# A change to a kernel

A Trainium2 kernel in raw Bass. Each change is traced through the code before it is run; then its result is given, and at the end why.

## The inputs

From the reference program:

~~~python
kernel_name = 'mk_conv_seq_d2_conv_nchw64_r4_22c021'
~~~

The reference program's inputs, by name, type and shape:

~~~text
x: float32 [8, 16, 64, 64]
L0_conv_ln_w: float32 [16]
L0_conv_ln_b: float32 [16]
L0_conv_dw_w: float32 [16, 1, 3, 3]
L0_conv_dw_b: float32 [16]
L0_conv_eca_w1: float32 [1, 1, 3]
L0_conv_eca_w2: float32 [1, 1, 3]
L0_conv_eca_w3: float32 [1, 1, 3]
L0_conv_eca_wc: float32 [1, 3, 3]
L0_conv_wq: float32 [16, 16]
L0_conv_wk: float32 [16, 16]
L0_conv_wv: float32 [16, 16]
L0_conv_down_w: float32 [8, 1, 2, 2]
L0_conv_down_b: float32 [8]
L0_conv_sa_w: float32 [1, 16]
L0_conv_sa_b: float32 [1]
L0_conv_po_w: float32 [16, 16]
L0_conv_po_b: float32 [16]
L1_conv_w_off: float32 [27, 16, 3, 3]
L1_conv_b_off: float32 [27]
L1_conv_w: float32 [16, 16, 3, 3]
L1_conv_b: float32 [16]
L1_conv_gamma: float32 [16]
L1_conv_beta: float32 [16]
~~~

## The kernel

This version passes the check below. Parts that the changes do not touch are left out, as marked.

~~~python
from contextlib import ExitStack
import numpy as np
import concourse.bass as bass
from concourse import mybir
F32 = mybir.dt.float32
BF16 = mybir.dt.bfloat16
ALU = mybir.AluOpType
ACT = mybir.ActivationFunctionType
AX = mybir.AxisListType
B, C, H, W = 8, 16, 64, 64
HW = H * W
P = B * C
WS = 8
NWR = H // WS
CS = C // 2
SCALE = CS ** -0.5
SHIFT = WS // 2
HE = H + SHIFT
K1 = WS * WS
K2 = (WS // 2) ** 2
CH = 512
NCH = HW // CH
RPC = CH // W
KK = 9
OC = 3 * KK
PAIRS = B // 2
BR = 4
NR = 2 * BR + 1
TOP = BR + 1
NBLK = -(-H // NR)
IR = TOP + NBLK * NR
LN_EPS, BN_EPS = 1e-6, 1e-5
FOLD = 27
AHEAD = NCH
_WCOLS = [("wq", C), ("wk", C), ("wv", C), ("po", C), ("sa", 1), ("woff", KK * OC), ("w", KK * C),
          ("ln_w", 1), ("ln_b", 1), ("dw_b", 1), ("po_b", 1), ("dw", KK), ("down", 4), ("down_b", 1),
          ("b", 1), ("gamma", 1), ("beta", 1)]
_RCOLS = [("w1", 3), ("w2", 3), ("w3", 3), ("wc", 9), ("sa_b", 1)]
_CCOLS = [("ident", P), ("eps_ln", 1), ("eps_bn", 1), ("bmask", B), ("bmod", PAIRS), ("h0", B), ("h1", B), ("ec", C), ("wide", 2 * P - B), ("spread", 4 * P), ("bmt", P), ("osum", P),
          ("negx", 1), ("kxadd", 1), ("xg", CH), ("jrel", NR),
          ("jabs", NBLK * NR), ("yabs", H * KK)]
def _columns(spec):
    at, out = 0, {}
    for name, n in spec:
        out[name] = (at, at + n)
        at += n
    return out, at
WCOL, NWC = _columns(_WCOLS)
RCOL, NRC = _columns(_RCOLS)
CCOL, NCC = _columns(_CCOLS)
def constants():
    c = np.zeros((P, NCC), np.float32)
    def put(name, a):
        c[:a.shape[0], CCOL[name][0]:CCOL[name][1]] = a.reshape(a.shape[0], -1)
# ... lines 55 to 71 left out
    put("jrel", np.tile(np.arange(NR) - float(BR), (P, 1)))
    put("jabs", np.tile(np.arange(NBLK * NR) * 1.0, (P, 1)))
    y, k = np.meshgrid(np.arange(H), np.arange(KK), indexing="ij")
    put("yabs", np.tile((y + k // 3 - 1.0).reshape(1, -1), (P, 1)))
# ... lines 76 to 83 left out
def build(nc, x, wpack, rpack, boff, consts, selc, out):
    ctx = ExitStack()
    with ctx:
        def sb(name, shape, dt=F32):
            return ctx.enter_context(nc.sbuf_tensor(name, shape, dt))
        def sem(name):
            return ctx.enter_context(nc.semaphore(name))
        px_dram = nc.dram_tensor("px_scratch", (B, 3, KK, HW), BF16, kind="Internal").ap()
# ... lines 92 to 98 left out
        MEAN, WQ, WK, WV, PO, SA = range(6)
# ... lines 100 to 102 left out
        rs = two[:, 0, CH:CH + HW // C]
        small = sb("small", [P, 64])
        ecab = sb("ecab", [B, 128])
        flag = sb("flag", [1, 1], mybir.dt.int32)
        def cutter(name, n):
            region, at = sb(name, [P, n]), [0]
            def cut(k):
                if k is None:
                    at[0] = 0
                    return None
                at[0] += k
                assert at[0] <= n, (name, at[0], n)
                return region[:, at[0] - k:at[0]]
            return cut
# ... lines 117 to 142 left out
        on = cut2(2 * P).rearrange("p (u k) -> p u k", u=2)
# ... lines 144 to 149 left out
        py = x0t[:, 0:H * PAIRS * KK]
        ab = x0t[:, H * PAIRS * KK:H * PAIRS * KK + 2 * KK * W].rearrange("p (u k) -> p u k", u=2)
        x0 = x0t[:, :]
        PS = ctx.enter_context(nc.psum_tensor("PS", [P, 8, 512], F32))
        def w_(name):
            return wr[:, WCOL[name][0]:WCOL[name][1]]
        def r_(name):
            return rp[:, RCOL[name][0]:RCOL[name][1]]
        def c_(name, parts=P):
            return cst[0:parts, CCOL[name][0]:CCOL[name][1]]
        def grid(flat, c):
            return flat.rearrange("p (r c) -> p r c", c=c)
# ... lines 162 to 170 left out
        def mid(ap, n):
            return ap.unsqueeze(1).to_broadcast([ap.shape[0], n, ap.shape[1]])
        def end(ap, n):
            return ap.unsqueeze(len(ap.shape)).to_broadcast(list(ap.shape) + [n])
        def done(n, per=1):
            return (n + 3) * per
        def free(n, per=1):
            return (n + 1) * per
# ... lines 179 to 201 left out
        px_in, px_ready, row_out, fold_ready = sem("px_in"), sem("px_ready"), sem("row_out"), sem("fold_ready")
        is_ready, im_ready, im_out = sem("is_ready"), sem("im_ready"), sem("im_out")
        ad_ready, aa_ready, ar_ready, aw_ready = sem("ad_ready"), sem("aa_ready"), sem("ar_ready"), sem("aw_ready")
        bc_ready, ab_ready, wt_ready, t_ready = sem("bc_ready"), sem("ab_ready"), sem("wt_ready"), sem("t_ready")
        u_ready, os_ready = sem("u_ready"), sem("os_ready")
        off_max, off_row, off_step, flag_ready = sem("off_max"), sem("off_row"), sem("off_step"), sem("flag_ready")
        abs_ready, part_ready = sem("abs_ready"), sem("part_ready")
        ob_ready, ot2_ready, z_ready, bn_step = sem("ob_ready"), sem("ot2_ready"), sem("z_ready"), sem("bn_step")
        bn_sum, bn_mean, bn_sq, bn_var, bn_std, bn_aff = [sem("bn_" + n) for n in "sum mean sq var std aff".split()]
        f_ready, r_ready, stored = sem("f_ready"), sem("r_ready"), sem("stored")
        def branches(eng, streams, passes):
            eng.wait_ge(flag_ready, 1)
            large = eng.value_load(flag[0:1, 0:1], min_val=0, max_val=1)
            with eng.If(large == 0):
                streams()
                eng.nop()
            with eng.Else():
                with eng.Fori(0, PAIRS) as g:
                    with eng.Fori(0, NBLK) as band:
                        passes(g * NBLK + band, g, band)
                eng.nop()
        def stream(eng, pair):
            def chunks(f):
                f(0, 0)
                with eng.Fori(0, (NCH - 2) // 2) as i:
                    f(2 * i + 1, 1)
                    f(2 * i + 2, 0)
                f(NCH - 1, 1)
            with eng.Fori(0, PAIRS - 1) as g:
                pair(g, False, chunks)
            pair(PAIRS - 1, True, chunks)
        block = ctx.enter_context(nc.Block())
        LAST = 2
# ... lines 235 to 249 left out
                sp.wait_ge(xs_in, 64 * (j + 1))
                sp.sem_inc(xs_ready, 1)
            sp.sem_inc(px_done, 2)
            with sp.Fori(0, NCH // 2) as step:
                i = step * 2
                for u in range(2):
                    n = i + u
                    sp.wait_ge(lo_ready, done(n))
                    for b in range(B):
                        row, h = OC * (b % PAIRS) + KK, b // PAIRS
                        sp.dma_start(px_dram[b, :, :, bass.ds(n * CH, CH)].rearrange("s k c -> k s c"),
                                     spl[row:row + KK, u, :, h * CH:(h + 1) * CH]).then_inc(px_stored[u], 16)
                    sp.wait_ge(px_stored[u], 16 * B * (step + 1))
                    sp.sem_inc(px_done, 1)
            def load_px(count, g, first, n):
                for h in range(2):
                    sp.dma_start(sx[3 * KK * h:3 * KK * (h + 1), bass.ds(first, n)],
                                 px_dram[bass.ds(g + h * PAIRS, 1), :, :, bass.ds(first, n)].rearrange("b s k c -> (b s k) c")).then_inc(px_in, 16)
                sp.wait_ge(px_in, 32 * count + 32)
                sp.sem_inc(px_ready, 1)
            def all_px():
                with sp.Fori(0, NCH) as c:
                    load_px(c, 0, c * CH, CH)
                def next_px(g):
                    with sp.Fori(0, NCH) as c:
                        sp.wait_ge(bc_ready, done(g * H + c * RPC + RPC - 1))
                        load_px((g + 1) * NCH + c, g + 1, c * CH, CH)
                with sp.Fori(0, PAIRS - 1) as g:
                    next_px(g)
            def pass_px(p, g, band):
                sp.wait_ge(bc_ready, p * H + LAST)
                load_px(p, g, 0, HW)
            branches(sp, all_px, pass_px)
            with sp.Fori(0, 4) as n:
                sp.wait_ge(r_ready, n + 1)
                sp.dma_start(out.rearrange("b c h w -> (b c) (h w)")[:, bass.ds(n * 1024, 1024)],
                             z[:, bass.ds(n * 1024, 1024)]).then_inc(stored, 16)
            sp.wait_ge(stored, 64)
        @block.gpsimd
        def _(pool):
            pool.memset(v0, 0.0).then_inc(pads_ready, 1)
            pool.memset(xp[:, :], 0.0).then_inc(pads_ready, 1)
            pool.wait_ge(ln_ready, done(NCH - 1))
            pool.tensor_copy(xe3[:, H:HE, 0:W], xe3[:, 0:SHIFT, 0:W]).then_inc(ext_ready, 1)
            pool.wait_ge(ext_ready, 1)
            pool.tensor_copy(xe3[:, :, W:HE], xe3[:, :, 0:SHIFT]).then_inc(ext_ready, 1)
            pool.sem_inc(staged, 4)
            pool.wait_ge(k_out, done(NCH - 1))
            pool.wait_ge(q_out, done(NCH - 1))
            pool.wait_ge(v_out, done(NCH - 1))
            pool.wait_ge(down_step, 8 * NCH)
            with pool.Fori(0, 32 // 2) as step:
                i = step * 2
                for u in range(2):
                    n = i + u
                    pool.wait_ge(vt_ready, free(n))
                    pool.sem_inc(pool_turn, 1)
                    pool.tensor_tensor(
                        kb[:, u].rearrange("p w (b k) -> p w b k", b=B),
                        kw[:, bass.ds(n * 2 * K1, 2 * K1)].rearrange("p (w k) -> p w k", w=2).unsqueeze(2).to_broadcast([P, 2, B, K1]),
                        mid(c_("h0"), 2).unsqueeze(3).to_broadcast([P, 2, B, K1]), ALU.mult).then_inc(staged, 1)
                    pool.tensor_tensor(
                        kvb[:, u].rearrange("p w t (b k) -> p (w t) b k", b=B),
                        kv[:, bass.ds(n * 4 * K2, 4 * K2)].rearrange("p (w k) -> p w k", w=4).unsqueeze(2).to_broadcast([P, 4, B, K2]),
                        mid(c_("h1"), 4).unsqueeze(3).to_broadcast([P, 4, B, K2]), ALU.mult).then_inc(staged, 1)
            pool.wait_ge(ye_out, done(31))
            pool.tensor_copy(ye3[:, 0:SHIFT, SHIFT:HE], ye3[:, H:HE, SHIFT:HE]).then_inc(yext_ready, 1)
            pool.wait_ge(yext_ready, 1)
            pool.tensor_copy(ye3[:, 0:H, 0:SHIFT], ye3[:, 0:H, W:HE]).then_inc(yext_ready, 1)
            pool.sem_inc(gx_ready, 2)
            with pool.Fori(0, NCH // 2) as step:
                for u in range(2):
                    n = 2 * step + u
                    pool.wait_ge(sg_ready, done(n))
                    pool.sem_inc(pool_turn, 1)
                    pool.tensor_tensor(two[:, u, CH:], two[:, u, CH:], x1[:, bass.ds(n * CH, CH)], ALU.mult).then_inc(gx_ready, 1)
            pool.sem_inc(rest_ready, 2)
            pool.memset(wt, 0.0).then_inc(zeros_ready, 1)
            with pool.Fori(0, NCH // 2) as step:
                i = step * 2
                for u in range(2):
                    n = i + u
                    pool.wait_ge(hi_ready, done(n))
                    pool.wait_ge(lo_ready, n + 2)
                    pool.sem_inc(pool_turn, 1)
                    pool.tensor_tensor(rest, two[0:PAIRS * OC, u, :], spl[0:PAIRS * OC, u, 0, :], ALU.subtract).then_inc(rest_ready, 1)
            pool.wait_ge(om_ready, done(NCH - 1, 2))
            pool.memset(img4[:, 0:TOP], 0.0).then_inc(zeros_ready, 1)
            pool.memset(img4[:, TOP + H:IR], 0.0).then_inc(zeros_ready, 1)
            pool.sem_inc(ad_ready, 2)
            pool.sem_inc(aw_ready, 2)
            pool.sem_inc(fold_ready, 2)
            pool.wait_ge(tr_ready, done(NCH - 1))
            pool.wait_ge(py_out, done(NCH - 1, 2))
            pool.wait_ge(mk_out, done(NCH - 1, 2))
            def stage(g, yc, u, h):
                pool.tensor_tensor(
                    two[:, u, :].rearrange("p (r h c) -> p r h c", h=2, c=W)[:, :, h, :],
                    xp3[:, bass.ds(RPC * yc + 1, RPC), 1:1 + W],
                    c_("bmask")[:, bass.ds(g + h * PAIRS, 1)].unsqueeze(2).to_broadcast([P, RPC, W]),
                    ALU.mult).then_inc(is_ready, 1)
            def difference(g, yc, rows_of_band):
                rows = bass.ds(RPC * yc, RPC)
                pool.tensor_tensor(
                    aw4[:, rows],
                    py4[:, rows, bass.ds(g, 1), :].rearrange("p r g k -> p (r g) k").unsqueeze(3).to_broadcast([P, RPC, KK, NR]),
                    mid(rows_of_band, RPC).unsqueeze(2).to_broadcast([P, RPC, KK, NR]), ALU.subtract).then_inc(ad_ready, 1)
            def modulate(n, g, yc):
                rows = bass.ds(RPC * yc, RPC)
                pool.wait_ge(ar_ready, done(n))
                pool.sem_inc(pool_turn, 1)
                pool.tensor_tensor(
                    aw4[:, rows], aw4[:, rows],
                    mk4[:, rows, bass.ds(g, 1), :].rearrange("p r g k -> p (r g) k").unsqueeze(3).to_broadcast([P, RPC, KK, NR]),
                    ALU.mult).then_inc(aw_ready, 1)
            def tables_ahead():
                pool.wait_ge(zeros_ready, 3)
                difference(0, 0, c_("jrel"))
                modulate(0, 0, 0)
                def pair(g, last, chunks):
                    def chunk(c, u, end=False):
                        s = g * NCH + c
                        for r in range(RPC):
                            pool.wait_ge(u_ready, done(s * RPC + r))
                            pool.sem_inc(pool_turn, 1)
                            pool.tensor_tensor(uu[:, r % 4, FOLD:2 * FOLD, :], uu[:, r % 4, FOLD:2 * FOLD, :],
                                               uu[:, r % 4, 0:FOLD, :], ALU.add).then_inc(fold_ready, 1)
                            if r == 0 and not last:
                                pool.wait_ge(bc_ready, done(s * RPC))
                                pool.sem_inc(pool_turn, 1)
                            if r in (1, 2) and not last:
                                stage(g + 1, c, u, r - 1)
                            nxt = (g + 1, 0) if end else (g, c + 1)
                            if r == 0 and not (last and end):
                                difference(*nxt, c_("jrel"))
                            if r == 6 and not (last and end):
                                modulate(s + 1, *nxt)
                    chunks(lambda c, u: chunk(c, u, isinstance(c, int) and c == NCH - 1))
                stream(pool, pair)
            def tables(p, g, band):
                pool.wait_ge(zeros_ready, 3)
                for yc in range(NCH):
                    pool.wait_ge(im_ready, free(NCH + p * NCH + yc))
                    pool.sem_inc(pool_turn, 1)
                    for h in range(2):
                        stage(g, yc, yc % 2, h)
                pool.wait_ge(abs_ready, 1)
                pool.wait_ge(u_ready, p * H + LAST)
                pool.sem_inc(pool_turn, 1)
                for yc in range(NCH):
                    difference(g, yc, c_("jabs")[:, bass.ds(band * NR, NR)])
                for yc in range(NCH):
                    modulate(p * NCH + yc, g, yc)
            branches(pool, tables_ahead, tables)
        @block.vector
        def _(dve):
            v = nc.vector
            for s, n in ((xc_ready, 2), (xn_ready, 2),
                         (max_ready, 4), (sub_ready, 4), (sum_ready, 4), (rcp_ready, 2), (on_ready, 4),
                         (yc_ready, 2), (tt_ready, 2), (xl_ready, 2), (om_out, 4),
                         (is_ready, 4), (mid_ready, 2), (lo_ready, 2), (u_ready, 2), (os_ready, 2), (ob_ready, 4)):
                dve.sem_inc(s, n)
            dve.wait_ge(w_in, 80)
            bm = c_("bmask")
            v.tensor_scalar(bd[:, MEAN, :].rearrange("p (b c) -> p b c", b=B), end(bm, C), 1.0 / C, None, ALU.mult).then_inc(bd_ready, 1)
            for slot, name in ((WQ, "wq"), (WK, "wk"), (WV, "wv"), (PO, "po")):
                v.tensor_tensor(bd[:, slot, :].rearrange("p (b c) -> p b c", b=B), mid(w_(name), B), end(bm, C), ALU.mult).then_inc(bd_ready, 1)
            v.tensor_scalar(bd[:, SA, :].rearrange("p (b c) -> p b c", b=B), end(bm, C), w_("sa"), None, ALU.mult).then_inc(bd_ready, 1)
            for h in range(2):
                part = slice(64 * h, 64 * (h + 1))
                v.tensor_tensor(
                    woff[part, 0:3].rearrange("p t (b k) -> p t b k", b=PAIRS),
                    w_("woff")[part, 3 * h * OC:3 * (h + 1) * OC].rearrange("p (t k) -> p t k", k=OC).unsqueeze(2).to_broadcast([64, 3, PAIRS, OC]),
                    mid(c_("bmod")[part], 3).unsqueeze(3).to_broadcast([64, 3, PAIRS, OC]), ALU.mult).then_inc(bd_ready, 1)
            v.tensor_tensor(
                woff[:, 3:6].rearrange("p t (b k) -> p t b k", b=PAIRS),
                w_("woff")[:, 6 * OC:9 * OC].rearrange("p (t k) -> p t k", k=OC).unsqueeze(2).to_broadcast([P, 3, PAIRS, OC]),
                mid(c_("bmod"), 3).unsqueeze(3).to_broadcast([P, 3, PAIRS, OC]), ALU.mult).then_inc(bd_ready, 1)
            v.tensor_copy(selb[:, :, :].rearrange("p k m -> p (k m)"), two[0:2 * 3 * KK, :, :].rearrange("p a b -> p (a b)")[:, 0:KK * P]).then_inc(bd_ready, 1)
            v.tensor_scalar(bcol[:, :], bcol[:, :], c_("kxadd", PAIRS * OC), None, ALU.add).then_inc(bd_ready, 1)
            v.memset(ecab[:, :], 0.0).then_inc(bd_ready, 1)
            dve.wait_ge(bd_ready, 12)
            def deviations(n, u):
                rows = bass.ds(n * RPC, RPC)
                dve.wait_ge(mu_ready, done(n))
                v.tensor_tensor(xe3[:, rows, 0:W], x03[:, rows, :], grid(PS[:, u, :], W), ALU.subtract).then_inc(xc_ready, 1)
            def normalise(n, u):
                rows = bass.ds(n * RPC, RPC)
                dve.wait_ge(rb_ready, done(n))
                v.tensor_tensor(xe3[:, rows, 0:W], xe3[:, rows, 0:W], grid(PS[:, u, :], W), ALU.mult).then_inc(xn_ready, 1)
            with dve.Fori(0, NCH // 2) as step:
                for u in range(2):
                    deviations(2 * step + u, u)
            dve.wait_ge(std_ready, 1)
            v.reciprocal(rs, rs).then_inc(rstd_ready, 1)
            dve.wait_ge(sq_ready, done(NCH - 1))
            with dve.Fori(0, NCH // 2) as step:
                for u in range(2):
                    normalise(2 * step + u, u)
            def halve(n):
                dve.wait_ge(v_out, done(n))
                dve.wait_ge(k_out, done(n))
                for tap in range(4):
                    for t, src in enumerate((kw, vw)):
                        o = kv4[:, bass.ds(NWR * n, NWR), t, :].rearrange("p w (r s) -> p w r s", r=4)
                        s4 = src[:, bass.ds(n * CH, CH)].rearrange("p (w r a s b) -> p a b w r s", r=4, a=2, s=4, b=2)[:, tap // 2, tap % 2]
                        if tap == 0:
                            ins = v.tensor_scalar(o, s4, w_("down")[:, 0:1], w_("down_b") if t == 0 else 0.0, ALU.mult, ALU.add)
                        else:
                            dve.wait_ge(down_step, 8 * n + 2 * tap - 1 + t)
                            ins = v.scalar_tensor_tensor(o, s4, w_("down")[:, tap:tap + 1], o, ALU.mult, ALU.add)
                        ins.then_inc(down_step, 1)
            with dve.Fori(0, NCH) as n:
                halve(n)
            def scores(n, u):
                dve.wait_ge(s_ready, done(n))
                s0 = PS[:, u, :].rearrange("p (b k) -> p b k", b=B)
                s1 = PS[:, 2, 0:P].rearrange("p (b k) -> p b k", b=B)
                v.reduce_max(sm[:, u, 0, 0:B], s0, axis=AX.X).then_inc(max_ready, 1)
                v.reduce_max(sm[:, u, 0, B:2 * B], s1, axis=AX.X).then_inc(max_ready, 1)
                dve.wait_ge(pt_ready, free(n))
                dve.wait_ge(max_ready, done(n, 2))
                v.tensor_tensor(ee[:, u, 0:B * K1].rearrange("p (b k) -> p b k", b=B), s0,
                                end(sm[:, u, 0, 0:B], K1), ALU.subtract).then_inc(sub_ready, 1)
                v.tensor_tensor(ee[:, u, B * K1:].rearrange("p (b k) -> p b k", b=B), s1,
                                end(sm[:, u, 0, B:2 * B], K2), ALU.subtract).then_inc(sub_ready, 1)
            def sums(n, u):
                dve.wait_ge(exp_ready, done(n))
                v.reduce_sum(sm[:, u, 1, 0:B], ee[:, u, 0:B * K1].rearrange("p (b k) -> p b k", b=B), axis=AX.X).then_inc(sum_ready, 1)
                v.reduce_sum(sm[:, u, 1, B:2 * B], ee[:, u, B * K1:].rearrange("p (b k) -> p b k", b=B), axis=AX.X).then_inc(sum_ready, 1)
                dve.wait_ge(sum_ready, done(n, 2))
                v.reciprocal(sm[:, u, 2, :], sm[:, u, 1, :]).then_inc(rcp_ready, 1)
                dve.wait_ge(rcp_ready, done(n))
                dve.wait_ge(o_ready, done(n))
                dve.wait_ge(ot_ready, free(n))
                for hd in range(2):
                    v.tensor_tensor(on[:, u, :].rearrange("p (b c) -> p b c", b=B)[:, :, CS * hd:CS * (hd + 1)],
                                    PS[:, 3, hd * P:(hd + 1) * P].rearrange("p (b c) -> p b c", b=B)[:, :, CS * hd:CS * (hd + 1)],
                                    end(sm[:, u, 2, B * hd:B * (hd + 1)], CS), ALU.mult).then_inc(on_ready, 1)
            taps = [(0, 0)] + [(dy, dx) for dy in (-1, 0, 1) for dx in (-1, 0, 1) if (dy, dx) != (0, 0)]
            def conv_taps(which, row, rows, before):
                for t in which:
                    dy, dx = taps[t]
                    wcol = w_("dw")[:, 3 * (dy + 1) + dx + 1:3 * (dy + 1) + dx + 2]
                    if isinstance(row, int) and row == 0 and dy < 0:
                        continue
                    skip = isinstance(row, int) and row + rows == H and dy > 0
                    ca, cb = max(0, -dx), W - max(0, dx)
                    src = xe3[:, bass.ds(row + dy, rows - skip), ca + dx:cb + dx]
                    dst = x13[:, bass.ds(row, rows - skip), ca:cb]
                    if t == 0:
                        ins = v.tensor_scalar(dst, src, wcol, w_("dw_b"), ALU.mult, ALU.add)
                    else:
                        dve.wait_ge(conv_step, before + (t if not (isinstance(row, int) and row == 0 and t > 3) else t - 3))
                        ins = v.scalar_tensor_tensor(dst, src, wcol, dst, ALU.mult, ALU.add)
                    ins.then_inc(conv_step, 1)
            for n in range(4):
                scores(n, n % 2)
                conv_taps(range(3 * n, min(KK, 3 * n + 3)), 0, 1, 0)
                if n >= 1:
                    sums(n - 1, (n - 1) % 2)
            with dve.Fori(1, NWR) as i:
                for jj, which in enumerate((range(0, 3), range(3, 5), range(5, 7), range(7, 9))):
                    scores(4 * i + jj, jj % 2)
                    conv_taps(which, WS * i - WS + 1, WS, KK * i - 3)
                    sums(4 * i + jj - 1, (jj - 1) % 2)
            sums(31, 1)
            conv_taps(range(KK), H - WS + 1, WS - 1, KK * NWR - 3)
            dve.wait_ge(conv_step, KK * (NWR + 1) - 3)
            v.reduce_sum(small[:, 0:1], x1[:, (H - WS + 1) * W:], axis=AX.X).then_inc(eca_step, 1)
            dve.wait_ge(eca_step, 1)
            v.tensor_scalar(small[:, 16:32], c_("ec"), small[:, 0:1], None, ALU.mult).then_inc(eca_step, 1)
            dve.wait_ge(eca_sum, 1)
            v.tensor_scalar(ecab[:, 4:20], PS[0:B, 6, 0:C], 1.0 / HW, None, ALU.mult).then_inc(eca_step, 1)
            dve.wait_ge(eca_step, 3)
            steps = 3
            for t in range(3):
                for j, d in enumerate((1, 2, 4)):
                    zz = ecab[:, 33 + 20 * j:33 + 20 * j + C]
                    src = ecab[:, 4 + (t - 1) * d:4 + (t - 1) * d + C]
                    wc = r_("w%d" % (j + 1))[0:B, t:t + 1]
                    if t == 0:
                        ins = v.tensor_scalar(zz, src, wc, None, ALU.mult)
                    else:
                        dve.wait_ge(eca_step, steps - 2)
                        ins = v.scalar_tensor_tensor(zz, src, wc, zz, ALU.mult, ALU.add)
                    ins.then_inc(eca_step, 1)
                    steps += 1
            for j in range(3):
                for t in range(3):
                    src = ecab[:, 32 + 20 * j + t:32 + 20 * j + t + C]
                    wc = r_("wc")[0:B, 3 * j + t:3 * j + t + 1]
                    acc = ecab[:, 92:92 + C]
                    dve.wait_ge(eca_step, steps)
                    if j == t == 0:
                        ins = v.tensor_scalar(acc, src, wc, None, ALU.mult)
                    else:
                        ins = v.scalar_tensor_tensor(acc, src, wc, acc, ALU.mult, ALU.add)
                    ins.then_inc(eca_step, 1)
                    steps += 1
            dve.wait_ge(eca_step, steps)
            v.tensor_copy(ecab[:, 92:92 + C], ecab[:, 92:92 + C]).then_inc(eca_pre, 1)
            dve.wait_ge(eca_back, 1)
            v.tensor_tensor(small[:, 32:48], PS[:, 6, 32:48], c_("ec"), ALU.mult).then_inc(eca_step, 1)
            dve.wait_ge(eca_step, steps + 1)
            v.reduce_sum(small[:, 1:2], small[:, 32:48], axis=AX.X).then_inc(eca_step, 1)
            dve.wait_ge(eca_step, steps + 2)
            dve.wait_ge(yext_ready, 2)
            def yc_(n, u):
                dve.wait_ge(po_ready, free(n))
                v.tensor_scalar(grid(two[:, u, 0:CH], W), ye3[:, bass.ds(n * RPC, RPC), 0:W],
                                small[:, 1:2], w_("down_b"), ALU.mult, ALU.add).then_inc(yc_ready, 1)
            def mix(n, u):
                dve.wait_ge(gx_ready, done(n))
                v.tensor_tensor(two[:, u, 0:CH], two[:, u, 0:CH], two[:, u, CH:], ALU.add).then_inc(tt_ready, 1)
            def residual(n, u):
                dve.wait_ge(po_ready, done(n))
                v.scalar_tensor_tensor(xp3[:, bass.ds(n * RPC + 1, RPC), 1:1 + W], grid(PS[:, 2 + u, :], W), w_("po_b"),
                                       x03[:, bass.ds(n * RPC, RPC), :], ALU.add, ALU.add).then_inc(xl_ready, 1)
            yc_(0, 0)
            yc_(1, 1)
            mix(0, 0)
            with dve.Fori(0, (NCH - 2) // 2) as step:
                for u in range(2):
                    n = 2 * step + u + 1
                    yc_(n + 1, u)
                    mix(n, 1 - u)
                    residual(n - 1, u)
            mix(NCH - 1, 1)
            residual(NCH - 2, 0)
            residual(NCH - 1, 1)
            with dve.Fori(0, NCH // 2) as step:
                i = step * 2
                for u in range(2):
                    n = i + u
                    dve.wait_ge(om_ready, done(n, 2))
                    dve.wait_ge(tr_ready, free(n))
                    dve.wait_ge(rest_ready, free(n))
                    for h in range(2):
                        v.scalar_tensor_tensor(two[0:PAIRS * OC, u, h * CH:(h + 1) * CH], PS[0:PAIRS * OC, 2 * h + u, :],
                                               bcol[:, :], c_("xg", PAIRS * OC), ALU.add, ALU.add).then_inc(om_out, 1)
                    dve.wait_ge(rest_ready, done(n))
                    v.tensor_copy(spl[0:PAIRS * OC, u, 1, :], rest).then_inc(mid_ready, 1)
                    dve.wait_ge(mid_ready, done(n))
                    v.tensor_tensor(spl[0:PAIRS * OC, u, 2, :], rest, spl[0:PAIRS * OC, u, 1, :], ALU.subtract).then_inc(lo_ready, 1)
            def stage(n, u):
                dve.wait_ge(im_ready, free(n))
                for h in range(2):
                    v.tensor_tensor(
                        two[:, u, :].rearrange("p (r h c) -> p r h c", h=2, c=W)[:, :, h, :],
                        xp3[:, bass.ds(RPC * n + 1, RPC), 1:1 + W],
                        c_("bmask")[:, h * PAIRS:h * PAIRS + 1].unsqueeze(2).to_broadcast([P, RPC, W]),
                        ALU.mult).then_inc(is_ready, 1)
            dve.wait_ge(tr_ready, done(NCH - 1))
            stage(0, 0)
            stage(1, 1)
            dve.wait_ge(py_out, done(NCH - 1, 2))
            v.tensor_reduce(small[:, 10:11], py, AX.X, ALU.max, apply_absolute_value=True).then_inc(off_max, 1)
            stage(2, 0)
            stage(3, 1)
            dve.wait_ge(off_row, 1)
            v.reduce_max(small[0:1, 11:12], PS[0:1, 3, 0:P], axis=AX.X).then_inc(off_step, 1)
            dve.wait_ge(off_step, 1)
            v.tensor_scalar(flag[:, :], small[0:1, 11:12], float(BR), None, ALU.is_gt).then_inc(flag_ready, 1)
            with dve.Fori(2, NCH // 2) as step:
                for u in range(2):
                    stage(2 * step + u, u)
            def products(n, y, u, u4):
                dve.wait_ge(t_ready, done(n))
                v.tensor_tensor(
                    uu[:, u4].rearrange("p (b a) o -> p b a o", b=3), PS[:, 3 * u:3 * u + 3, 0:432].rearrange("p b (a o) -> p b a o", o=C),
                    aw4[:, bass.ds(y, 1), :, :].rearrange("p y (b k) j -> p (y b) (k j)", b=3).unsqueeze(3).to_broadcast([P, 3, 3 * NR, C]),
                    ALU.mult).then_inc(u_ready, 1)
            def total(y, g):
                return os4[:, bass.ds(y, 1), bass.ds(g, 1), :].rearrange("p y g o -> p (y g o)")
            def interpolate_all():
                def pair(g, last, chunks):
                    def add(n, y, u):
                        dve.wait_ge(fold_ready, done(n))
                        v.tensor_reduce(total(y, g), uu[:, u, FOLD:, :].rearrange("p a o -> p o a"), AX.X, ALU.add).then_inc(os_ready, 1)
                    def chunk(c, u):
                        s = g * NCH + c
                        dve.wait_ge(aw_ready, done(s))
                        for r in range(RPC):
                            products(s * RPC + r, c * RPC + r, r % 2, r % 4)
                            if r > 0 or not isinstance(c, int) or c > 0:
                                add(s * RPC + r - 1, c * RPC + r - 1, (r - 1) % 4)
                    chunks(chunk)
                    add(g * H + H - 1, H - 1, 3)
                stream(dve, pair)
            def interpolate(p, g, band):
                with dve.Fori(0, H // RPC) as step:
                    y0 = step * RPC
                    dve.wait_ge(aw_ready, p * NCH + NCH + LAST)
                    for r in range(RPC):
                        u = r % 2
                        y = y0 + r
                        n = p * H + y
                        products(n, y, u, u)
                        dve.wait_ge(u_ready, done(n))
                        dve.wait_ge(os_ready, n + LAST)
                        v.tensor_reduce(small[:, 16:32], uu[:, u].rearrange("p a o -> p o a"), AX.X, ALU.add).then_inc(part_ready, 1)
                        dve.wait_ge(part_ready, n + 1)
                        v.tensor_tensor(total(y, g), total(y, g), small[:, 16:32], ALU.add).then_inc(os_ready, 1)
            dve.wait_ge(flag_ready, 1)
            large = dve.value_load(flag[0:1, 0:1], min_val=0, max_val=1)
            with dve.If(large == 0):
                interpolate_all()
                dve.wait_ge(os_ready, done(PAIRS * H - 1))
            with dve.Else():
                dve.wait_ge(px_done, done(NCH - 1))
                v.memset(osam, 0.0).then_inc(off_step, 1)
                dve.wait_ge(off_step, 2)
                v.tensor_tensor(py4, py4, c_("yabs").rearrange("p (r k) -> p r k", k=KK).unsqueeze(2).to_broadcast([P, H, PAIRS, KK]),
                                ALU.add).then_inc(abs_ready, 1)
                with dve.Fori(0, PAIRS) as g:
                    with dve.Fori(0, NBLK) as band:
                        interpolate(g * NBLK + band, g, band)
                dve.wait_ge(os_ready, done(NBLK * PAIRS * H - 1))
            with dve.Fori(0, NCH // 2) as step:
                i = step * 2
                for u in range(2):
                    n = i + u
                    dve.wait_ge(ot2_ready, free(n))
                    for h in range(2):
                        v.tensor_copy(two[:, u, :].rearrange("p (r h c) -> p r h c", h=2, c=W)[:, :, h, :],
                                      osam[:, bass.ds(n * CH, CH)].rearrange("p (r c) -> p r c", c=W)).then_inc(ob_ready, 1)
            dve.wait_ge(z_ready, done(NCH - 1, 2))
            v.reduce_sum(small[:, 2:3], small[:, 8:16], axis=AX.X).then_inc(bn_sum, 1)
            dve.wait_ge(bn_mean, 1)
            v.tensor_scalar(small[:, 4:5], PS[:, 2, 0:1], -1.0 / (B * HW), None, ALU.mult).then_inc(bn_step, 1)
            dve.wait_ge(bn_std, 1)
            v.reciprocal(small[:, 6:7], small[:, 6:7]).then_inc(bn_step, 1)
            dve.wait_ge(bn_step, 2)
            v.tensor_tensor(small[:, 6:7], small[:, 6:7], w_("gamma"), ALU.mult).then_inc(bn_step, 1)
            dve.wait_ge(bn_step, 3)
            v.scalar_tensor_tensor(small[:, 7:8], small[:, 4:5], small[:, 6:7], w_("beta"), ALU.mult, ALU.add).then_inc(bn_aff, 1)
            with dve.Fori(0, 4) as n:
                dve.wait_ge(f_ready, n + 1)
                zc = z[:, bass.ds(n * 1024, 1024)]
                v.tensor_tensor(grid(zc, W), grid(zc, W), xp3[:, bass.ds(n * 16 + 1, 16), 1:1 + W], ALU.add).then_inc(r_ready, 1)
        @block.scalar
        def _(act):
            a = nc.scalar
            act.dma_start(wr[:, :], wpack).then_inc(w_in, 16)
            act.dma_start(rp[:, :], rpack.to_broadcast([P, NRC])).then_inc(w_in, 16)
            act.dma_start(bcol[:, :], boff).then_inc(w_in, 16)
            for s, n in ((k_out, 2), (q_staged, 4), (ln_ready, 2), (sq_ready, 2), (q_out, 2), (v_out, 2), (exp_ready, 2), (vt_out, 6), (pt_out, 4),
                         (ye_out, 2), (sg_ready, 2), (hi_ready, 2), (row_out, 2), (mk_out, 4), (py_out, 4), (im_out, 6), (ab_ready, 4), (wt_ready, 4), (aa_ready, 2), (ar_ready, 2), (z_ready, 4)):
                act.sem_inc(s, n)
            def squares(n, u):
                act.wait_ge(xc_ready, done(n))
                act.wait_ge(var_ready, free(n))
                act.sem_inc(act_turn, 1)
                a.activation(grid(two[:, u, 0:CH], W), xe3[:, bass.ds(n * RPC, RPC), 0:W], ACT.Square).then_inc(sq_ready, 1)
            def affine(n):
                rows = xe3[:, bass.ds(n * RPC, RPC), 0:W]
                act.wait_ge(xn_ready, done(n))
                act.sem_inc(act_turn, 1)
                a.activation(rows, rows, ACT.Identity, bias=w_("ln_b"), scale=w_("ln_w")).then_inc(ln_ready, 1)
            act.wait_ge(bd_ready, 12)
            squares(0, 0)
            squares(1, 1)
            with act.Fori(1, NCH // 2) as step:
                for u in range(2):
                    squares(2 * step + u, u)
            act.wait_ge(var_ready, done(NCH - 1))
            a.activation(rs, PS[:, 2, 0:HW // C], ACT.Sqrt, bias=c_("eps_ln")).then_inc(std_ready, 1)
            with act.Fori(0, NCH) as n:
                affine(n)
            with act.Fori(0, NCH // 2) as step:
                i = step * 2
                for u in range(2):
                    n = i + u
                    act.wait_ge(qkv_ready, done(n))
                    for dst, bank, s in ((kw, 2 + u, k_out), (vw, 4 + u, v_out), (qw, u, q_out)):
                        a.activation(dst[:, bass.ds(n * CH, CH)].rearrange("p (j r c) -> p r j c", j=NWR, r=WS),
                                     PS[:, bank, :].rearrange("p (r j c) -> p r j c", j=NWR, r=WS), ACT.Copy).then_inc(s, 1)
            def values(n, u):
                act.wait_ge(vt_ready, done(n))
                act.wait_ge(o_ready, free(n))
                for h in range(2):
                    a.activation(v0[64 * h:64 * (h + 1), u, :, :, h, :],
                                 PS[64 * h:64 * (h + 1), 4, 0:256].rearrange("p (w a b c) -> p w a b c", w=2, a=4, b=2)[:, :, :, h, :],
                                 ACT.Copy).then_inc(vt_out, 1)
                a.activation(v1[:, u].rearrange("p w k -> p (w k)"), PS[:, 4, 256:512], ACT.Copy).then_inc(vt_out, 1)
            def exps(n, u):
                act.wait_ge(sub_ready, done(n, 2))
                a.activation(ee[:, u, :], ee[:, u, :], ACT.Exp, scale=SCALE).then_inc(exp_ready, 1)
            def probs(n, u):
                act.wait_ge(pt_ready, done(n))
                act.wait_ge(o_ready, free(n))
                a.activation(pts[:, u, 0:4, :].rearrange("p t k -> p (t k)"), PS[:, 6, :], ACT.Copy).then_inc(pt_out, 1)
                a.activation(pts[:, u, 4, :], PS[:, 7, 0:P], ACT.Copy).then_inc(pt_out, 1)
            def write(n, row, col):
                act.wait_ge(ot_ready, done(n))
                for_rows = ye3[:, bass.ds(row, WS), col:col + 2 * WS] if not isinstance(row, int) else ye3[:, row:row + WS, col:col + 2 * WS]
                a.activation(for_rows.rearrange("p r (w c) -> p w r c", w=2),
                             PS[:, 5, 0:P].rearrange("p (w r c) -> p w r c", w=2, r=WS), ACT.Copy).then_inc(ye_out, 1)
            act.wait_ge(pads_ready, 2)
            def stage(n, u):
                act.wait_ge(vt_ready, free(n))
                act.sem_inc(act_turn, 1)
                a.activation(qs[:, u], qw[:, bass.ds(n * 2 * K1, 2 * K1)].rearrange("p (w k) -> p w k", w=2), ACT.Copy).then_inc(q_staged, 1)
                a.activation(vs[:, u], vw[:, bass.ds(n * 2 * K1, 2 * K1)].rearrange("p (w k) -> p w k", w=2).unsqueeze(2).to_broadcast([P, 2, 2, K1]),
                             ACT.Copy).then_inc(q_staged, 1)
# ... lines 756 to 768 left out
            def four(i, last):
                for jj in range(4):
                    n = 4 * i + jj
                    probs(n - 1, (jj - 1) % 2)
                    values(n, jj % 2)
                    if not last or jj < 3:
                        stage(n + 1, (jj + 1) % 2)
                    exps(n, jj % 2)
                    write(n - 2, WS * i + SHIFT - (WS if jj < 2 else 0), 16 * ((jj - 2) % 4) + SHIFT)
# ... lines 778 to 783 left out
            act.wait_ge(conv_step, KK * NWR - 3)
            a.activation(x1[:, 0:(H - WS + 1) * W], x1[:, 0:(H - WS + 1) * W], ACT.Copy, accum_out=small[:, 3:4]).then_inc(x1_sum, 1)
            act.wait_ge(x1_sum, 1)
            a.activation(small[:, 48:64], c_("ec"), ACT.Copy, scale=small[:, 3:4]).then_inc(x1_sum, 1)
            act.wait_ge(eca_pre, 1)
            a.activation(ecab[:, 108:108 + C], ecab[:, 92:92 + C], ACT.Sigmoid).then_inc(eca_gate, 1)
# ... lines 790 to 811 left out
            def row(n, u, slot=None):
                act.wait_ge(bc_ready, done(n))
                a.activation(ab[:, u, 0:320], PS[:, 6, 0:320], ACT.Abs, bias=c_("negx")).then_inc(ab_ready, 1)
                a.activation(ab[:, u, 320:576], PS[:, 7, 0:256], ACT.Abs, bias=c_("negx")).then_inc(ab_ready, 1)
                act.wait_ge(t_ready, free(n))
                act.wait_ge(ab_ready, done(n, 2))
                for h in range(2):
                    a.activation(wt[W * h:W * (h + 1), u, :, W * h:W * (h + 1)],
                                 ab[W * h:W * (h + 1), u, :].rearrange("p (k c) -> p k c", k=KK), ACT.Relu, bias=1.0, scale=-1.0).then_inc(wt_ready, 1)
                    if slot is None or h == 1:
                        continue
                    a.activation(img4[:, bass.ds(slot, 1)].rearrange("p r k o -> p (r k o)"), PS[:, 7, 256:400], ACT.Copy).then_inc(row_out, 1)
            def image_chunk(n, yc, u):
                act.wait_ge(im_ready, done(n))
                act.sem_inc(act_turn, 1)
                for b, k in enumerate((3, 3, 2)):
                    a.activation(img4[:, bass.ds(RPC * yc + TOP + 3 * b, k)], PS[:, 4 * u + b, 0:144 * k].rearrange("p (r k o) -> p r k o", k=KK, o=C),
                                 ACT.Copy).then_inc(im_out, 1)
            def hat(n, yc, stage):
                rows = aw4[:, bass.ds(RPC * yc, RPC)].rearrange("p r k j -> p (r k j)")
                act.wait_ge((ad_ready, aa_ready)[stage], done(n))
                act.sem_inc(act_turn, 1)
                if stage == 0:
                    a.activation(rows, rows, ACT.Abs).then_inc(aa_ready, 1)
                else:
                    a.activation(rows, rows, ACT.Relu, bias=1.0, scale=-1.0).then_inc(ar_ready, 1)
# ... lines 838 to 840 left out
                def pair(g, last, chunks):
                    def chunk(c, u):
                        s = g * NCH + c
                        first, end = (isinstance(c, int) and c == e for e in (0, NCH - 1))
                        for r in range(RPC):
                            slot = TOP + H - RPC + r if first else None if last else c * RPC + (TOP - RPC + r)
                            row(s * RPC + r, r % 2, slot)
                            if r in (4, 6) and not (last and end):
                                hat(s + 1, 0 if end else c + 1, (r - 4) // 2)
                    chunks(chunk)
                stream(act, pair)
            def weights(p, g, band):
                act.wait_ge(t_ready, p * H + LAST)
                for yc in range(NCH):
                    image_chunk(NCH + p * NCH + yc, yc, yc % 2)
                for stage in range(2):
                    for yc in range(NCH):
                        hat(p * NCH + yc, yc, stage)
                with act.Fori(0, H // RPC) as step:
                    for r in range(RPC):
                        row(p * H + step * RPC + r, r % 2)
# ... lines 862 to 866 left out
            with act.Fori(0, NCH // 2) as step:
                i = step * 2
                for u in range(2):
                    n = i + u
                    act.wait_ge(ot2_ready, done(n))
                    for h in range(2):
                        part = slice(64 * h, 64 * (h + 1))
                        a.activation(z[part, bass.ds(n * CH, CH)].rearrange("p (b r c) -> p b r c", b=2, c=W),
                                     PS[part, 2 * u:2 * u + 2, :].rearrange("p b (r h c) -> p b r h c", h=2, c=W)[:, :, :, h, :],
                                     ACT.Identity, bias=w_("b")[part], accum_out=small[part, bass.ds(n + 8, 1)]).then_inc(z_ready, 1)
            act.wait_ge(z_ready, done(NCH - 1, 2))
            act.wait_ge(bn_step, 1)
            a.activation(aw[:, 0:HW], z, ACT.Square, bias=small[:, 4:5], accum_out=small[:, 5:6]).then_inc(bn_sq, 1)
            act.wait_ge(bn_var, 1)
            a.activation(small[:, 6:7], PS[:, 2, 1:2], ACT.Sqrt, bias=c_("eps_bn"), scale=1.0 / (B * HW)).then_inc(bn_std, 1)
            act.wait_ge(bn_aff, 1)
            with act.Fori(0, 4) as n:
                zc = z[:, bass.ds(n * 1024, 1024)]
                a.activation(zc, zc, ACT.Relu, bias=small[:, 7:8], scale=small[:, 6:7]).then_inc(f_ready, 1)
        @block.tensor
        def _(pe):
            def mm(o, l, r, start=True, stop=True):
                return nc.tensor.matmul(o, l, r, start=start, stop=stop)
            for s, n in ((rb_ready, 2), (mu_ready, 2), (var_ready, 2), (qkv_ready, 2), (s_ready, 2), (vt_ready, 2), (pt_ready, 2), (o_ready, 2),
                         (ot_ready, 2), (gate_ready, 2), (po_ready, 2), (om_ready, 4), (tr_ready, 2), (im_ready, 2), (bc_ready, 2),
                         (t_ready, 2), (ot2_ready, 2)):
                pe.sem_inc(s, n)
            pe.wait_ge(x_in, 16)
            pe.wait_ge(bd_ready, 12)
            def means(n, u):
                pe.wait_ge(xc_ready, free(n))
                mm(PS[:, u, :], bd[:, MEAN, :], x0[:, bass.ds(n * CH, CH)]).then_inc(mu_ready, 1)
            def variances(n, u):
                pe.wait_ge(sq_ready, done(n))
                for q in (2 * n, 2 * n + 1):
                    at = CCOL["wide"][0] + P - B - B * q
                    ins = mm(PS[:, 2, 0:HW // C], cst[:, at:at + P], two[:, u, HW // C * (q % 2):HW // C * (q % 2 + 1)],
                             start=q == 0, stop=q == C - 1)
                ins.then_inc(var_ready, 1)
# ... lines 906 to 932 left out
            def scores(n, u):
                pe.wait_ge(staged, done(n, 2))
                pe.wait_ge(q_staged, done(n, 2))
                pe.wait_ge(sub_ready, 2 * n + 4)
                for w in range(2):
                    mm(PS[64 * w:64 * (w + 1), u, :], qs[:, u, w, :], kb[:, u, w, :])
                    ins = mm(PS[64 * w:64 * (w + 1), 2, 0:P], qs[:, u, w, :], kvb[:, u, w, 0, :])
                ins.then_inc(s_ready, 1)
            def values(n, u):
                pe.wait_ge(vt_out, 3 * n + 6)
                for w in range(2):
                    nc.tensor.transpose(PS[:, 4, w * P:(w + 1) * P], vs[:, u, w].rearrange("p d k -> p (d k)"), ident)
                    ins = nc.tensor.transpose(PS[:, 4, 256 + w * P:256 + (w + 1) * P], kvb[:, u, w, 1, :], ident)
                ins.then_inc(vt_ready, 1)
            def probs(n, u):
                pe.wait_ge(exp_ready, done(n))
                pe.wait_ge(pt_out, 2 * n + 4)
                for t in range(5):
                    ins = nc.tensor.transpose(PS[:, 6, P * t:P * (t + 1)] if t < 4 else PS[:, 7, 0:P], ee[:, u, P * t:P * (t + 1)], ident)
                ins.then_inc(pt_ready, 1)
            def attend(n, u):
                pe.wait_ge(pt_out, done(n, 2))
                pe.wait_ge(vt_out, done(n, 3))
                pe.wait_ge(on_ready, 2 * n + 4)
                for w in range(2):
                    part = slice(64 * w, 64 * (w + 1))
                    for t in range(4):
                        mm(PS[part, 3, 32 * t:32 * (t + 1)], pts[:, u, t, part],
                           v0[:, u, w, t].rearrange("p b c -> p (b c)"))
                    ins = mm(PS[part, 3, P:2 * P], pts[:, u, 4, part], v1[:, u, w, :])
                ins.then_inc(o_ready, 1)
            def back(n, u):
                pe.wait_ge(on_ready, done(n, 2))
                pe.wait_ge(ye_out, n + 2)
                nc.tensor.transpose(PS[:, 5, 0:P], on[:, u, :], ident).then_inc(ot_ready, 1)
# ... lines 968 to 990 left out
            pe.wait_ge(x1_sum, 2)
            mm(PS[0:B, 6, 0:C], c_("bmask"), small[:, 16:32], stop=False)
            mm(PS[0:B, 6, 0:C], c_("bmask"), small[:, 48:64], start=False).then_inc(eca_sum, 1)
            pe.wait_ge(eca_gate, 1)
            pe.wait_ge(eca_step, 3)
            pe.wait_ge(pt_out, done(31, 2))
            mm(PS[:, 6, 32:48], cst[0:B, CCOL["bmt"][0]:CCOL["bmt"][1]], ecab[:, 108:108 + C]).then_inc(eca_back, 1)
            def gate(n, u):
                pe.wait_ge(yc_ready, done(n))
                pe.wait_ge(sg_ready, free(n))
                mm(PS[:, u, :], bd[:, SA, :], two[:, u, 0:CH]).then_inc(gate_ready, 1)
            def project(n, u):
                pe.wait_ge(tt_ready, done(n))
                pe.wait_ge(xl_ready, free(n))
                mm(PS[:, 2 + u, :], bd[:, PO, :], two[:, u, 0:CH]).then_inc(po_ready, 1)
# ... lines 1006 to 1014 left out
            def offsets(n, u):
                pe.wait_ge(om_out, free(n, 2))
                for h in range(2):
                    for t in range(6):
                        rows = 128 if t < 3 else 64
                        ins = mm(PS[0:PAIRS * OC, 2 * h + u, :], woff[0:rows, t, :],
                                 xs[0:rows, h, bass.ds(n * RPC + 2 * (t // 3), RPC), t % 3:t % 3 + W], start=t == 0, stop=t == 5)
                    ins.then_inc(om_ready, 1)
            def to_samples(n, u):
                pe.wait_ge(om_out, done(n, 2))
                pe.wait_ge(py_out, free(n, 2))
                pe.wait_ge(mk_out, free(n, 2))
                for r in range(RPC):
                    for h in range(2):
                        ins = mm(PS[64 * h:64 * (h + 1), 4 + 2 * u + r // 4, (r % 4) * PAIRS * OC:(r % 4 + 1) * PAIRS * OC],
                                 two[0:PAIRS * OC, u, h * CH + r * W:h * CH + (r + 1) * W], ident[0:PAIRS * OC, 0:PAIRS * OC])
                ins.then_inc(tr_ready, 1)
# ... lines 1032 to 1042 left out
            def image_row(bank, at, u, r):
                return mm(PS[:, bank, at:at + KK * C], two[:, u, P * r:P * (r + 1)], w_("w"))
            def image_chunk(n, u):
                pe.wait_ge(is_ready, done(n, 2))
                pe.wait_ge(im_out, free(n, 3))
                for r in range(RPC):
                    ins = image_row(4 * u + r // 3, 144 * (r % 3), u, r)
                ins.then_inc(im_ready, 1)
            def px(n, y, image=None, before=False):
                pe.wait_ge(ab_ready, 2 * n + 4)
                if before:
                    pe.wait_ge(row_out, n + 2)
                if image is not None:
                    image_row(7, 256, *image)
                for k in range(KK):
                    o = PS[:, 6, W * k:W * (k + 1)] if k < 5 else PS[:, 7, W * (k - 5):W * (k - 4)]
                    ins = mm(o, selb[:, k, :], sx[:, bass.ds(y * W, W)])
                ins.then_inc(bc_ready, 1)
            def taps(n, y, u, band):
                pe.wait_ge(wt_ready, done(n, 2))
                pe.wait_ge(u_ready, free(n))
                for k in range(KK):
                    ins = mm(PS[:, 3 * u + k // 3, 144 * (k % 3):144 * (k % 3 + 1)], wt[:, u, k, :],
                             img4[:, bass.ds(y + k // 3 if band is None else band * NR + TOP, NR), k, :])
                ins.then_inc(t_ready, 1)
# ... lines 1068 to 1072 left out
            pe.wait_ge(off_max, 1)
            mm(PS[0:1, 3, 0:P], small[:, 10:11], ident).then_inc(off_row, 1)
            with pe.Fori(1, NCH // 2) as step:
                for u in range(2):
# ... lines 1077 to 1084 left out
                    def chunk(c, u):
                        s = g * NCH + c
                        first, end = (isinstance(c, int) and c == e for e in (0, NCH - 1))
                        here = first or not last
                        for r in range(RPC):
                            n = s * RPC + r
                            if r < RPC - 1:
                                px(n + 1, c * RPC + r + 1, (1 - u, r + 1) if here else None, here)
                            elif not (last and end):
                                pe.wait_ge(px_ready, s + 2)
                                if not last:
                                    pe.wait_ge(is_ready, done(s + AHEAD, 2))
                                px(n + 1, 0 if end else (c + 1) * RPC, (u, 0) if not last else None, here)
                            taps(n, c * RPC + r, r % 2, None)
# ... lines 1099 to 1128 left out
            pe.wait_ge(bn_sum, 1)
            mm(PS[:, 2, 0:1], c_("osum"), small[:, 2:3]).then_inc(bn_mean, 1)
            pe.wait_ge(bn_sq, 1)
            mm(PS[:, 2, 1:2], c_("osum"), small[:, 5:6]).then_inc(bn_var, 1)
def kernel(**inputs):
    import concourse.bacc as bacc
# ... lines 1135 to 1137 left out
    def head1(m):
        return np.concatenate([np.zeros((CS, m.shape[1]), np.float32), m])
# ... lines 1140 to 1149 left out
    arrays = {
        "x": a["x"],
        "wpack": np.tile(np.concatenate([parts[n] for n, _ in _WCOLS], axis=1), (B, 1)),
        "rpack": np.concatenate([rows[n].reshape(1, -1) for n, _ in _RCOLS], axis=1),
        "boff": np.tile(a[L1 + "b_off"][:, None], (PAIRS, 1)),
# ... lines 1155 to 1157 left out
    aps = [nc.dram_tensor("in_" + n, v.shape, F32, kind="ExternalInput").ap() for n, v in arrays.items()]
    o = nc.dram_tensor("out_0", (B, C, H, W), F32, kind="ExternalOutput").ap()
# ... lines 1160 to 1163 left out
~~~

## The check

Each version is built for the chip and then run in the instruction-level simulator with its race detector on. The run must end, and the outputs must be finite and agree with the reference within bounds. A version can fail by a data race, a semaphore race, a deadlock, NaN or inf, wrong values, a read of memory that it has not written, or a refusal by the build. The simulator fills memory that was never written with NaN and refuses most reads of bytes that still belong to an earlier tile.

## Change 1, to the kernel above

~~~diff
--- before.py
+++ after.py
@@ -610,7 +610,7 @@
             dve.wait_ge(off_row, 1)
             v.reduce_max(small[0:1, 11:12], PS[0:1, 3, 0:P], axis=AX.X).then_inc(off_step, 1)
             dve.wait_ge(off_step, 1)
-            v.tensor_scalar(flag[:, :], small[0:1, 11:12], float(BR), None, ALU.is_gt).then_inc(flag_ready, 1)
+            v.tensor_scalar(flag[:, :], small[0:1, 11:12], 1.0, None, ALU.is_gt).then_inc(flag_ready, 1)
             with dve.Fori(2, NCH // 2) as step:
                 for u in range(2):
                     stage(2 * step + u, u)
~~~

### Trace

1. The diff has one hunk, in the Vector block. The scalar in `v.tensor_scalar(flag[:, :], small[0:1, 11:12], ..., ALU.is_gt)` goes from `float(BR)`, which is 4.0, to 1.0. It touches the int32 value `flag`, and through it the arm that every `branches(...)` call and the Vector `If` takes. No buffer, bank, shape or semaphore count is altered.

2. Is the operand legal? It is still an immediate on VectorE, and the Trainium skill's Vector page says an immediate is fp32. The output is 0 or 1, inside `min_val=0, max_val=1`. This closes.

3. Which inputs change arm? `small[:, 10:11]` holds the largest absolute `py` per partition, and `reduce_max` takes the overall maximum. A maximum in (1, 4] used to run the stream and now runs the passes. `setup_inputs` is not printed. A window of `BR = 4`, with NR = 9 rows per tap, suggests offsets above 1, so the `Else` arm is likely.

4. Is the pass arithmetic right for such offsets? `yabs` adds y + k//3 - 1, and `jabs` counts 0..71. Bands 0..7 read `img4` rows 5..13 up to 68..76, and IR = 5 + 72 = 77. Rows below `TOP` are not used, and rows from `TOP + H` on are zeroed. The eight bands cover every source row once and `total` accumulates them after `v.memset(osam, 0.0)`. Values agree.

5. Is `osam` free to be cleared? The `Else` arm waits `px_done >= done(7)` = 10. SP adds 2 and then one per chunk, each after `px_stored`, so 10 means all eight chunks are stored. `off_step` stood at 1 and the memset makes 2. This closes.

6. Vector pass counts. `aw_ready` starts at 2; pass 0 waits 0 + 8 + 2 = 10, after all eight `modulate` calls, and pass 31 waits 258 = 2 + 256. `os_ready` starts at 2: row 0 waits 2, row 1000 waits 1002, and the final wait is 2050 = 2 + 2048. `part_ready` waits n + 1. The scratch `small[:, 16:32]` is rewritten only after the preceding add. No deadlock here.

7. SP: pass p waits `bc_ready >= 64p + 2`, which is row 64p - 1 finished, so `sx` is free; `px_in` reaches 32p + 32. Pool `difference` waits `u_ready >= 64p + 2`, so the preceding pass's products have read `aw4`. Both close.

8. Is the handover of `is_ready` from Vector to Pool ordered? Vector adds 4, then 2 per stage: stage 6 makes 18 and stage 7 makes 20. PE `image_chunk(7, 1)` waits `done(7, 2)` = 20. In the `Else` arm, Pool's first stage is number 8. It waits `im_ready >= free(8)` = 9. PE starts that semaphore at 2, so 9 means chunk 6 is finished, and chunk 6 waited only for `is_ready >= 18`.

9. Does another wait place Vector stage 7 before Pool stage 8? `flag_ready` is incremented before `dve.Fori(2, NCH // 2)`, hence before stages 4..7. Pool's `zeros_ready` is its own; `tr_ready`, `py_out` and `mk_out` belong to earlier work. `abs_ready`, which does follow stage 7, is waited on only after all of Pool's stage loop. Vector stage 7 needs `im_ready >= 8`, so it may still be running when `im_ready` reaches 9.

10. Consequence: with `is_ready` at 18, either Vector's two increments for stage 7 or Pool's two for stage 8 can raise it to 20. PE chunk 7 would then read `two[:, 1]` while stage 7 writes it. The stream arm does not have this opening: `pool.wait_ge(bc_ready, done(s * RPC))` comes before its first `stage`, and PE reaches that row only after its initial image chunks.

11. Does usual timing hide it? Stage 7 can start once chunk 5 is done, and Pool starts after chunk 6, so the values may well come out right. The lack of an ordering edge remains for a detector that follows edges.

12. Remaining places. Later Pool stages are the only producers of `is_ready`: stage 9 waits `im_ready >= 10`, and pass 1 begins at stage 16 with 17. ACT `weights` waits `t_ready >= 64p + 2` before rewriting `img4`. PE's pass loop is left out, so its counts are not judged. The arm runs 2048 rows in place of 256, which is longer but finite.

13. Weighing: values and counts hold up in the pass arm. The weak point is the wait for 20 on `is_ready`, which two engines' increments can meet. It matters only if the drawn offsets exceed 1, which is probable. The forecast is a semaphore race, with a pass left open if offsets stay small or the detector does not see this handover.

Verdict before the run: it fails with a semaphore race (chance of passing: 42 in 100).

### Result

The version failed with a semaphore race.

~~~text
SemaphoreRace: Pool (I-1124) increments semaphore 172:is_ready from 20 to 21 and is not ordered after PE (I-11855)'s wait for it >= 20, which can be met by DVE (I-2080) (incremented it to 19), DVE (I-2093) (incremented it to 20) and also by DVE (I-2080) (incremented it to 19) and this update: on hardware the wait may pass after either.
~~~

## Trying a fix

Steps 8 to 10 found it: Pool's stage 8 waits only for `im_ready >= 9`, which PE chunk 6 gives, while the PE wait for `is_ready >= 20` belongs to chunk 7. The message's 19 and 20 are Vector stage 7; its 21 is Pool's first product.

~~~diff
--- before.py
+++ after.py
@@ -388,4 +388,5 @@
                 stream(pool, pair)
             def tables(p, g, band):
+                pool.wait_ge(im_ready, done(NCH - 1))
                 pool.wait_ge(zeros_ready, 3)
                 for yc in range(NCH):
~~~

`done(NCH - 1)` is 10, which `im_ready` reaches only when PE chunk 7 has passed its wait for 20, so Pool's increments to 21 and 22 come after it. In later passes the count is already met. The initial chunks need Vector and ACT but no Pool pass, so a deadlock is unlikely. The left-out PE lines of the pass arm, now exercised further, carry the remaining risk of a second fault. Chance of passing: 82 in 100.

The patched version passed the check.

The pass confirms that the added order satisfies the detector in the pass arm; the patched version was not run on a chip. It cures the fault and keeps the threshold of 1.0. It gives up the overlap of Pool's first `stage` with PE chunk 7. The forecast that PE's initial chunks need no Pool pass rests partly on left-out lines. The printed lines show another place, which was not tried: `pool.wait_ge(abs_ready, 1)` moved ahead of Pool's stage loop would order Pool's increments after both of Vector's for stage 7, since Vector raises `abs_ready` after that stage.

## Why change 1 failed

The message names a Pool increment that is not ordered after the PE wait that did not count it. Order after the increments that the wait counted would also do, and Pool's increment had neither. The version before the change passed with the same code in the pass arm, so these inputs took the stream arm then, where `pool.wait_ge(bc_ready, done(s * RPC))` holds back Pool's first `stage`; the PE order behind it is partly left out.

A chip could be harmed: the Trainium skill's architecture page describes engines as independent and synchronised only through semaphores, so PE could read half of `two[:, 1]` before Vector writes it. No run here showed wrong data.

The trace in hindsight. Steps 8 to 10 decided it. The message's mix is one Vector and one Pool increment, a case beside the pairs of two that step 10 listed. The result settles step 3's guess about the arm that the unprinted inputs take, and step 11's doubt whether the detector follows this edge. Step 10's account of the stream arm leaned on partly left-out PE lines, and step 12 set aside the counts of the pass loop. The patched version's pass supports steps 4 to 7 in the simulator, and no second fault was named.

To carry over. When a change to a threshold may switch the arm that runs, check each semaphore whose producer changes engine on entering that arm: it is enough that the waits ahead of the new producer's first increment imply that the last consumer wait on the old producer has passed, or that the increments which that wait counts have been made.
